# A change to a kernel

A Trainium2 kernel in raw Bass for eight cores. Each change is traced through the code before it is run; then its result is given, and at the end why.

## The inputs

From the reference program:

~~~python
kernel_name = 'mk_prb_d1_jaxref_1024_09bb2d'
def setup_inputs(seed: int = 0):
    np.random.seed(seed)
    _w = jnp.asarray
    def _L0_attn_setup():
        import jax, jax.numpy as jnp
        from jax import lax
        import numpy as np
        import math
        EMBED_DIM = 1024
        NUM_HEADS = 16
        REDUCTION = 2
        key = jax.random.key(seed)
        ks = jax.random.split(key, 11)
        B, N, C = (2, 4096, EMBED_DIM)
        s = 1.0 / math.sqrt(C)
        return {'x': jax.random.normal(ks[0], (B, N, C), jnp.float32), 'q_w': jax.random.normal(ks[1], (C, C), jnp.float32) * s, 'q_b': jax.random.normal(ks[2], (C,), jnp.float32) * s, 'k_w': jax.random.normal(ks[3], (C, C), jnp.float32) * s, 'k_b': jax.random.normal(ks[4], (C,), jnp.float32) * s, 'v_w': jax.random.normal(ks[5], (C, C), jnp.float32) * s, 'v_b': jax.random.normal(ks[6], (C,), jnp.float32) * s, 'conv_w': jax.random.normal(ks[7], (C, 1, 3), jnp.float32) * 0.5, 'conv_b': jax.random.normal(ks[8], (C,), jnp.float32) * 0.1, 'out_w': jax.random.normal(ks[9], (C, C), jnp.float32) * s, 'out_b': jax.random.normal(ks[10], (C,), jnp.float32) * s}
    _L0_attn_in = _L0_attn_setup()
    def _L0_ffn_setup():
        import jax, jax.numpy as jnp
        import numpy as np
        H = 1024
        I = 4096
        E = 4
        LN_EPS = 1e-12
        def _layer_norm(x, gamma, beta, eps=LN_EPS):
            mu = jnp.mean(x, axis=-1, keepdims=True)
            var = jnp.mean(jnp.square(x - mu), axis=-1, keepdims=True)
            return (x - mu) * jax.lax.rsqrt(var + eps) * gamma + beta
        key = jax.random.key(seed)
        ks = jax.random.split(key, 8)
        B, S = (4, 512)
        scale = 0.02
        return {'hidden_states': jax.random.normal(ks[0], (B, S, H), jnp.float32), 'W_router': jax.random.normal(ks[1], (H, E), jnp.float32) * scale, 'W1': jax.random.normal(ks[2], (E, H, I), jnp.float32) * scale, 'b1': jax.random.normal(ks[3], (E, I), jnp.float32) * scale, 'Wo': jax.random.normal(ks[4], (I, H), jnp.float32) * scale, 'bo': jax.random.normal(ks[5], (H,), jnp.float32) * scale, 'ln_gamma': jnp.ones((H,), jnp.float32), 'ln_beta': jnp.zeros((H,), jnp.float32)}
    _L0_ffn_in = _L0_ffn_setup()
    _d = {
        "L0_attn_x": _L0_attn_in["x"],
        "L0_attn_q_w": _L0_attn_in["q_w"],
        "L0_attn_q_b": _L0_attn_in["q_b"],
        "L0_attn_k_w": _L0_attn_in["k_w"],
        "L0_attn_k_b": _L0_attn_in["k_b"],
        "L0_attn_v_w": _L0_attn_in["v_w"],
        "L0_attn_v_b": _L0_attn_in["v_b"],
        "L0_attn_conv_w": _L0_attn_in["conv_w"],
        "L0_attn_conv_b": _L0_attn_in["conv_b"],
        "L0_attn_out_w": _L0_attn_in["out_w"],
        "L0_attn_out_b": _L0_attn_in["out_b"],
        "L0_ffn_W_router": _L0_ffn_in["W_router"],
        "L0_ffn_W1": _L0_ffn_in["W1"],
        "L0_ffn_b1": _L0_ffn_in["b1"],
        "L0_ffn_Wo": _L0_ffn_in["Wo"],
        "L0_ffn_bo": _L0_ffn_in["bo"],
        "L0_ffn_ln_gamma": _L0_ffn_in["ln_gamma"],
        "L0_ffn_ln_beta": _L0_ffn_in["ln_beta"],
    }
    _x0 = _d["L0_attn_x"]
    _d["L0_attn_x"] = jax.random.normal(jax.random.fold_in(jax.random.key(seed), 1), (16, 2048, 1024), dtype=_x0.dtype)
    del _x0
    return _d
~~~

## The kernel

This version passes the check below. Parts that the changes do not touch are left out, as marked.

~~~python
import numpy as np
import contextlib
import concourse.bass as bass
import concourse.mybir as mybir
from concourse.bass_utils import run_bass_kernel_spmd
F32 = mybir.dt.float32
BF16 = mybir.dt.bfloat16
I32 = mybir.dt.int32
U8 = mybir.dt.uint8
AF = mybir.ActivationFunctionType
ALU = mybir.AluOpType
AX = mybir.AxisListType
N_CORES = 8
D = 1024
CC = 8
NE = 4
NIS = 8
NH = 16
# ... lines 19 to 27 left out
class Emitter:
    def __init__(self):
        self.ops = {e: [] for e in ENGS}
    def emit(self, eng, fn, waits=(), incs=()):
        ws = tuple((s, v) for (s, v) in waits if v and v > 0)
        for s, k in incs:
            s.n += k
        self.ops[eng].append((fn, ws, tuple(incs)))
    def run(self, eng_name, eng):
        for fn, waits, incs in self.ops[eng_name]:
# ... lines 38 to 42 left out
def pack_inputs(inputs):
# ... lines 44 to 57 left out
    d["wr"] = f(wr.reshape(CC, 128, NE).transpose(1, 0, 2).reshape(128, CC * NE))
    w1 = np.asarray(inputs["L0_ffn_W1"], np.float32)
    d["w1"] = f(w1.reshape(NE, CC, 128, NIS, 512).transpose(0, 3, 2, 1, 4)
                .reshape(NE * NIS, 128, CC * 512))
    b1 = np.asarray(inputs["L0_ffn_b1"], np.float32)
    d["b1"] = f(b1.reshape(NE, 32, 128).transpose(0, 2, 1).reshape(NE * 128, 32))
    wo = np.asarray(inputs["L0_ffn_Wo"], np.float32)
    d["wo"] = f(wo.reshape(NIS, 4, 128, D).transpose(0, 2, 1, 3).reshape(NIS, 128, 4 * D))
# ... lines 66 to 75 left out
def build_nc(seq=2048, nb=2, debug=False):
    NT = seq // 128
    KEYS = seq // 2
    NKC = KEYS // 128
    NKB = max(1, KEYS // 512)
    NQB = seq // 512
    NTB = NQB
    XCOL = seq + 8
    nc = bass.Bass("TRN2", target_bir_lowering=False)
    x_d = nc.dram_tensor("x", [nb * seq, D], F32, kind="ExternalInput").ap()
    out_d = nc.dram_tensor("out", [nb * seq, D], F32, kind="ExternalOutput").ap()
    qwT_d = nc.dram_tensor("qwT", [128, CC * D], F32, kind="ExternalInput").ap()
    kwT_d = nc.dram_tensor("kwT", [128, CC * D], F32, kind="ExternalInput").ap()
    vwT_d = nc.dram_tensor("vwT", [128, CC * D], F32, kind="ExternalInput").ap()
    owT_d = nc.dram_tensor("owT", [128, CC * D], F32, kind="ExternalInput").ap()
    qb_d = nc.dram_tensor("qb", [128, CC], F32, kind="ExternalInput").ap()
    kb_d = nc.dram_tensor("kb", [128, CC], F32, kind="ExternalInput").ap()
    convw_d = nc.dram_tensor("convw", [128, CC * 3], F32, kind="ExternalInput").ap()
    convb_d = nc.dram_tensor("convb", [128, CC], F32, kind="ExternalInput").ap()
    wr_d = nc.dram_tensor("wr", [128, CC * NE], F32, kind="ExternalInput").ap()
    w1_d = nc.dram_tensor("w1", [NE * NIS, 128, CC * 512], F32, kind="ExternalInput").ap()
# ... lines 97 to 103 stand in the diff
    perm_d = nc.dram_tensor("perm_d", [n_slots, 1], I32, kind="Internal").ap()
    tri_d = nc.dram_tensor("tri", [128, 128], F32, kind="ExternalInput").ap()
    eye_d = nc.dram_tensor("eye", [128, 128], F32, kind="ExternalInput").ap()
    st = contextlib.ExitStack()
    def sb(name, shape, dt):
        return st.enter_context(nc.sbuf_tensor(name, shape, dt))
# ... lines 110 to 120 stand in the diff
    sWo = [mksem(f"sWo{i}") for i in range(NIS)]
    sB1 = [mksem(f"sB1_{i}") for i in range(2)]
    sXG = [mksem(f"sXG{i}") for i in range(2)]
    sXA = [mksem(f"sXA{i}") for i in range(2)]
    sYO = [mksem(f"sYO{i}") for i in range(2)]
    sRT, sRT2, sRT3 = mksem("sRT"), mksem("sRT2"), mksem("sRT3")
    sT = mksem("sT")
    sSC = mksem("sSC")
    sV = mksem("sV")
    sG = mksem("sG")
    E = Emitter()
# ... lines 132 to 137 left out
    perm = sb("perm", [128, n_slots // 128], I32)
    convw_sb = sb("convw_sb", [128, CC * 3], F32)
    convb_sb = sb("convb_sb", [128, CC], F32)
    wr_f = sb("wr_f", [128, CC * NE], F32)
    vb_bf = sb("vb_bf", [1, D], BF16)
    eye_bf = sb("eye_bf", [128, 128], BF16)
    onesq_bf = sb("onesq_bf", [128, 128], BF16)
    murstd = sb("murstd", [128, 2 * nb * NT], F32)
    masks_all = sb("masks_all", [128, nb * NT * NE], F32)
# ... lines 147 to 149 left out
    arena_ctx = contextlib.ExitStack()
    xnT = arena_ctx.enter_context(nc.sbuf_tensor("xnT", [128, CC, XCOL], BF16))
    arena = arena_ctx.enter_context(nc.sbuf_tensor("arena", [128, 6 * D], F32))
# ... lines 153 to 157 left out
    mark = {
# ... lines 159 to 167 left out
    def barrier(extra=()):
        t, sc, v = sT.n, sSC.n, sV.n
        for eng in ENGS:
            w = []
            if eng != "tensor":
                w.append((sT, t))
            if eng != "scalar":
                w.append((sSC, sc))
            if eng != "vector":
                w.append((sV, v))
            w += list(extra)
            E.emit(eng, None, waits=w)
    def startup():
        sctx = contextlib.ExitStack()
        for dst, src in [(eye_f, eye_d), (qb_sb, qb_d), (kb_sb, kb_d),
                         (convw_sb, convw_d), (convb_sb, convb_d), (wr_f, wr_d)]:
            E.emit("gpsimd", lambda g, d_=dst, s_=src: g.dma_start(d_[:, :], s_[:, :]),
                   incs=[(sCONST, 16)])
        E.emit("gpsimd", lambda g: g.dma_start(vb_bf[:, :], rows_d[4:5, :]), incs=[(sCONST, 16)])
        E.emit("gpsimd", lambda g: g.dma_start(eye_bf[:, :], eye_d[:, :]), incs=[(sCONST, 16)])
        ld_consts = sCONST.n
        mark["consts"] = ld_consts
        E.emit("vector", lambda v: v.memset(onesq_bf[:, :], 1.0))
        E.emit("vector", lambda v: v.memset(ones_f[:, :], 1.0))
        E.emit("vector", lambda v: v.memset(ones_bf[:, :], 1.0))
        E.emit("vector", lambda v: v.memset(xnT[:, :, 0:8], 0.0))
        E.emit("vector", lambda v: v.memset(cst[:, 0:1], LN1_EPS))
        E.emit("vector", lambda v: v.memset(cst[:, 1:2], LN2_EPS), incs=[(sV, 1)])
        mark["ones_v"] = sV.n
# ... lines 197 to 229 stand in the diff
        ptr0 = ctxA.enter_context(nc.psum_tensor(f"psA_tr0_{b}", [128, 128], F32))
        ptr1 = ctxA.enter_context(nc.psum_tensor(f"psA_tr1_{b}", [128, 128], F32))
        ps_r = ctxA.enter_context(nc.psum_tensor(f"psA_r_{b}", [128, 2 * NE], F32))
        xnT32 = ctxA.enter_context(nc.sbuf_tensor(f"xnT32_{b}", [128, CC, 128], F32))
        dump_t = ctxA.enter_context(nc.sbuf_tensor(f"dumpA_{b}", [128, D], F32))
        ptr = [ptr0, ptr1]
        m_masks_prev = 0
        m_masks_par = [0, 0]
        m_evac = [0] * (2 * CC)
        NTOT = nb * NT
        xsl = [arena[:, 0:2 * D], arena[:, 4 * D:6 * D]]
        xn = arena[:, 2 * D:4 * D]
# ... lines 242 to 255 left out
        def emit_load(k):
            par = k % 2
            g0 = b * NT + 2 * k
            E.emit("sync", lambda s, g_=g0, p_=par: s.dma_start(
                xsl[p_].rearrange("p (a d) -> p a d", a=2),
                x_d[g_ * 128:(g_ + 2) * 128, :].rearrange("(a p) d -> p a d", p=128)),
                waits=[(sV, m_xslot_free[par]), (sV, mark["arena_fin"]),
# ... lines 263 to 265 left out
        def emit_accums(k):
            par = k % 2
            so = 8 * par
            xb = xsl[par]
            for a in range(2):
                w0 = ([(sX[par], loads[k]), (sV, m_stats_free[par]),
                       (sV, mark["arena_fin"] if k < 2 else 0),
                       (sT, mark["xnT_free"] if k < 2 else 0)]
# ... lines 274 to 278 left out
                E.emit("scalar", lambda s, xb_=xb, a_=a, so_=so: s.activation(
                    dump_t[:, :], xb_[:, a_ * D:(a_ + 1) * D], AF.Square,
                    accum_out=stats[:, so_ + 2 + a_:so_ + 3 + a_]),
                    waits=[(sSC, sSC.n)], incs=[(sSC, 1)])
            ms0s[k] = sSC.n
        def emit_smalls_lnexp(k):
            par = k % 2
            so = 8 * par
            g0 = b * NT + 2 * k
            E.emit("vector", lambda v, so_=so, g_=g0: v.tensor_scalar(
                murstd[:, g_:g_ + 2], stats[:, so_:so_ + 2], 1.0 / D, None, op0=ALU.mult),
# ... lines 290 to 296 left out
            E.emit("vector", lambda v, so_=so, g_=g0: v.tensor_tensor(
                stats[:, so_ + 6:so_ + 8], murstd[:, g_:g_ + 2], murstd[:, g_:g_ + 2],
# ... lines 299 to 310 left out
            E.emit("scalar", lambda s, so_=so, g_=g0: s.activation(
                murstd[:, NTOT + g_:NTOT + g_ + 2], stats[:, so_ + 6:so_ + 8],
# ... lines 313 to 315 left out
        def emit_xn(k):
            par = k % 2
            g0 = b * NT + 2 * k
            xb = xsl[par]
            for a in range(2):
                E.emit("vector", lambda v, xb_=xb, a_=a, g_=g0 + a: v.tensor_scalar(
                    xn[:, a_ * D:(a_ + 1) * D], xb_[:, a_ * D:(a_ + 1) * D],
                    murstd[:, g_:g_ + 1], murstd[:, NTOT + g_:NTOT + g_ + 1],
                    op0=ALU.subtract, op1=ALU.mult),
# ... lines 325 to 336 stand in the diff
            t0 = 2 * k
            m_router_prev2 = 0
            last_tr = 0
            for a in range(2):
                t = t0 + a
                for cc in range(CC):
                    ci = a * CC + cc
                    tp = ci % 2
                    E.emit("tensor", lambda t_, cc_=cc, tp_=tp, a_=a: t_.transpose(
                        ptr[tp_][:, :], xn[:, a_ * D + cc_ * 128:a_ * D + (cc_ + 1) * 128],
                        eye_f[:, :]),
                        waits=[(sV, mxns[k]), (sV, m_evacV[ci - 2]),
                               (sT, mark["xnT_free"] if (k == 0 and ci == 0) else 0)],
# ... lines 350 to 352 left out
                    E.emit("vector", lambda v, cc_=cc, tp_=tp: v.tensor_copy(
                        xnT32[:, cc_, :], ptr[tp_][:, :]),
# ... lines 355 to 358 left out
                    E.emit("scalar", lambda s, cc_=cc, t_=t: s.copy(
                        xnT[:, cc_, 8 + t_ * 128:8 + (t_ + 1) * 128], xnT32[:, cc_, :]),
                        waits=[(sV, m_evacV[ci]),
                               (sT, mark["xnT_free"] if (k == 0 and ci == 0) else 0)],
                        incs=[(sSC, 1)])
                    m_evacS[ci] = sSC.n
                for cc in range(CC):
                    ci = a * CC + cc
                    w = [(sV, m_evacV[ci])]
                    if cc == 0:
                        w.append((sV, m_lgt_prev[0]))
                    E.emit("tensor", lambda t_, cc_=cc, a_=a, f_=(cc == 0), l_=(cc == CC - 1):
                           t_.matmul(ps_r[:, 4 * a_:4 * a_ + 4], xnT32[:, cc_, :],
                                     wr_f[:, cc_ * NE:(cc_ + 1) * NE], start=f_, stop=l_),
                           waits=w, incs=[(sT, 1)] if cc == CC - 1 else ())
# ... lines 374 to 381 left out
        def emit_masks(k):
# ... lines 383 to 385 left out
            g0 = b * NT + 2 * k
            mo = NE * g0
            mprev = 0
            for e in range(NE):
                js = [j for j in range(NE) if j != e]
                ops = [ALU.is_gt if j < e else ALU.is_ge for j in js]
                w0 = [(sV, mlgts[k]), (sV, mprev), (sSC, ms2s[k])]
                if k == 0 and e == 0:
                    w0.append((sT, mark["masksT_free"]))
                E.emit("vector", lambda v, e_=e, mo_=mo, j_=js[0], o_=ops[0]: v.tensor_tensor(
                    masks_all[:, mo_ + e_:mo_ + e_ + 5:4], lgt[:, e_:e_ + 5:4],
                    lgt[:, j_:j_ + 5:4], op=o_),
                    waits=w0)
                E.emit("vector", lambda v, e_=e, so_=so, j_=js[1], o_=ops[1]: v.tensor_tensor(
                    stats[:, so_ + 4:so_ + 6], lgt[:, e_:e_ + 5:4],
                    lgt[:, j_:j_ + 5:4], op=o_))
                E.emit("vector", lambda v, e_=e, so_=so, j_=js[2], o_=ops[2]: v.tensor_tensor(
                    stats[:, so_ + 6:so_ + 8], lgt[:, e_:e_ + 5:4],
                    lgt[:, j_:j_ + 5:4], op=o_),
# ... lines 405 to 418 left out
        for kpair in range(NP):
            if kpair == 0:
                emit_load(0)
                emit_accums(0)
            emit_smalls_lnexp(kpair)
            if kpair + 1 < NP:
                emit_load(kpair + 1)
                emit_accums(kpair + 1)
            emit_xn(kpair)
# ... lines 428 to 441 stand in the diff
        v_sb = ctx.enter_context(nc.sbuf_tensor(f"v{b}", [128, NKC, NH, 65], BF16))
        wslot = ctx.enter_context(nc.sbuf_tensor(f"wslot{b}", [128, CC * D], BF16))
# ... lines 444 to 450 stand in the diff
            return sQW.n
        m_conv = 0
        for cc in range(CC):
            t1 = xnT[:, cc, 7:7 + 2 * (KEYS - 1) + 1:2]
            t2 = xnT[:, cc, 8:8 + 2 * (KEYS - 1) + 1:2]
            t3 = xnT[:, cc, 9:9 + 2 * (KEYS - 1) + 1:2]
            E.emit("vector", lambda v, t_=t1, cc_=cc: v.tensor_scalar(
                ar_fa[:, 0:KEYS], t_, convw_sb[:, 3 * cc_:3 * cc_ + 1], None, op0=ALU.mult),
                waits=[(sSC, m_A), (sV, mark["arena_fin"]), (sV, m_conv)],
                incs=[(sV, 1)])
            mvc = sV.n
            E.emit("vector", lambda v, t_=t2, cc_=cc: v.scalar_tensor_tensor(
                ar_fb[:, 0:KEYS], t_, convw_sb[:, 3 * cc_ + 1:3 * cc_ + 2], ar_fa[:, 0:KEYS],
                op0=ALU.mult, op1=ALU.add),
                waits=[(sV, mvc)], incs=[(sV, 1)])
            mvc = sV.n
            E.emit("vector", lambda v, t_=t3, cc_=cc: v.scalar_tensor_tensor(
                ar_fa[:, 0:KEYS], t_, convw_sb[:, 3 * cc_ + 2:3 * cc_ + 3], ar_fb[:, 0:KEYS],
                op0=ALU.mult, op1=ALU.add),
                waits=[(sV, mvc)], incs=[(sV, 1)])
            mvc = sV.n
            E.emit("vector", lambda v, cc_=cc: v.tensor_scalar(
                xdT[:, cc_, :], ar_fa[:, 0:KEYS], convb_sb[:, cc_:cc_ + 1], None, op0=ALU.add),
# ... lines 474 to 476 left out
        with (nc.psum_tensor(f"psC0{b}", [128, 512], F32) as pc0,
              nc.psum_tensor(f"psC1{b}", [128, 512], F32) as pc1):
# ... lines 479 to 482 left out
            for oc in range(CC):
                for tb in range(NQB):
                    pp = kmm % 2
                    kmm += 1
                    for cc in range(CC):
                        w = [(sQW, mq), (sSC, m_A), (sSC, m_ev[pp])] if cc == 0 else []
                        E.emit("tensor", lambda t_, oc_=oc, tb_=tb, cc_=cc, pp_=pp: t_.matmul(
# ... lines 490 to 493 left out
                            waits=w, incs=[(sT, 1)] if cc == CC - 1 else ())
# ... lines 495 to 502 left out
            for oc in range(CC):
                for kb in range(NKB):
# ... lines 505 to 507 left out
                    for cc in range(CC):
                        w = [(sQW, mk_), (sV, m_conv_all), (sSC, m_ev[pp])] if cc == 0 else []
                        E.emit("tensor", lambda t_, oc_=oc, kb_=kb, cc_=cc, pp_=pp, kl=klen:
# ... lines 511 to 514 left out
                               waits=w, incs=[(sT, 1)] if cc == CC - 1 else ())
# ... lines 516 to 523 left out
            E.emit("vector", lambda v: v.memset(v_sb[:, :, :, 64:65], 1.0),
                   waits=[(sV, mark["attn_free"])], incs=[(sV, 1)])
# ... lines 526 to 561 left out
        with (nc.psum_tensor(f"psS0{b}", [128, 1024], F32) as ps_s0,
              nc.psum_tensor(f"psS1{b}", [128, 1024], F32) as ps_s1,
              nc.psum_tensor(f"psOT0{b}", [128, 512], F32) as ps_ot0,
              nc.psum_tensor(f"psOT1{b}", [128, 512], F32) as ps_ot1,
              nc.psum_tensor(f"psOT2{b}", [128, 512], F32) as ps_ot2,
              nc.psum_tensor(f"psBC{b}", [128, 512], F32) as ps_bc):
# ... lines 568 to 602 left out
            def sigma_recip(pend):
                (pqb, ph_), pr = pend
                sl = (pqb * NH + ph_) % 2
                E.emit("vector", lambda v, r_=pr, sl_=sl: v.reciprocal(
                    rrows[sl_], ring[r_][64:65, :]),
                    waits=[(sT, m_ot[(pqb, ph_)]), (sT, m_bcpar[sl])], incs=[(sV, 1)])
                m_recip[(pqb, ph_)] = sV.n
            def sigma_rest(pend):
                nonlocal m_rcbc, m_otp_free
                (pqb, ph_), pr = pend
                sl = (pqb * NH + ph_) % 2
# ... lines 614 to 631 left out
            def load_xt(gt):
                px = gt % 2
                E.emit("sync", lambda s, gt_=gt, px_=px: s.dma_start(
                    ar_xbuf[px_], x_d[b * seq + gt_ * 128:b * seq + (gt_ + 1) * 128, :]),
                    waits=[(sV, m_xt_done.get(gt - 2, 0))], incs=[(sX[px], 16)])
# ... lines 637 to 679 left out
            for qb in range(NQB):
                for h in range(NH):
                    hp_, hh = h // 2, h % 2
                    eoff = (h % 2) * NKC * 512
                    for pair in range(NKC // 2):
# ... lines 685 to 689 left out
                        for j in range(2):
                            w = []
                            if j == 0:
                                if gp >= 2:
                                    w.append((sSC, pair_exp[gp - 2]))
                                else:
                                    w.append((sSC, m_kqv_sc))
                                    w.append((sV, m_v_done))
                            E.emit("tensor", lambda t_, hp2=hp_, hh2=hh, p_=pair, qb_=qb, par_=spar, j_=j:
                                   t_.matmul(ps_s[par_][:, j_ * 512:(j_ + 1) * 512],
                                             kT[64 * hh2:64 * (hh2 + 1), hp2,
                                                (2 * p_ + j_) * 128:(2 * p_ + j_ + 1) * 128],
# ... lines 702 to 710 left out
                            waits=we, incs=[(sSC, 1)])
                        m_exp[((qb, h), pair)] = sSC.n
                        pair_exp[gp] = sSC.n
                    if pend is not None:
                        sigma_recip(pend)
                    if pend2 is not None:
                        sigma_rest(pend2)
                        if pend2[0][1] == NH - 1:
# ... lines 719 to 732 stand in the diff
    TILE = 256
    NJ = (NTOK + NE * (TILE - 1)) // TILE
    NSL = NJ * (TILE // 128)
    NW1SLOT = 6
    def route():
        barrier()
        ctx = contextlib.ExitStack()
        def rsb(name, shape, dt=F32):
            return ctx.enter_context(nc.sbuf_tensor("rt_" + name, shape, dt))
        NTT = nb * NT
        NM = NTT * NE
# ... lines 744 to 748 left out
        cnt = rsb("cnt", [128, 4 * NE])
        cnti = rsb("cnti", [128, NE], I32)
# ... lines 751 to 754 left out
        zero = rsb("zero", [128, D])
        jio = rsb("jio", [1, NJ], I32)
        jf = rsb("jf", [1, 3 * NJ])
        pp = ctx.enter_context(nc.psum_tensor("rt_ps", [128, NM], F32))
        pt = ctx.enter_context(nc.psum_tensor("rt_pt", [128, NM], F32))
        def dve(fn, waits=()):
            E.emit("vector", fn, waits=list(waits) + [(sV, sV.n)], incs=[(sV, 1)])
# ... lines 762 to 767 left out
        E.emit("gpsimd", lambda g: g.iota(jio[:, :], [[1, NJ]], base=0, channel_multiplier=0),
               incs=[(sG, 1)])
        m_jio = (sG, sG.n)
        dve(lambda v: v.memset(onesf[:, :], 1.0))
        dve(lambda v: v.memset(fill[:, :], NTOK))
        m_fill = dve(lambda v: v.memset(zero[:, :], 0.0))
        E.emit("sync", lambda s: s.dma_start(perm_d.rearrange("(p t) o -> p (t o)", p=128), fill[:, :]),
               waits=[m_fill], incs=[(sRT2, 16)])
        E.emit("sync", lambda s: s.dma_start(xn_d[NTOK:NTOK + 128, :], zero[:, :]),
# ... lines 777 to 782 stand in the diff
        E.emit("tensor", lambda t: t.matmul(pt[:, :], onesf[:, :], masks_all[:, :], start=True, stop=True),
               waits=[m_fill], incs=[(sT, 1)])
        m_pt = (sT, sT.n)
        dve(lambda v: v.tensor_copy(pre[:, :], pp[:, :]), [m_pt])
        dve(lambda v: v.tensor_copy(tot[:, :], pt[:, :]))
        dve(lambda v: v.tensor_copy(cum[0][:, :], tot[:, :]))
        cur, sh = 0, 1
        while sh < NTT:
            w = sh * NE
            dve(lambda v, a=cur, w_=w: v.tensor_copy(cum[1 - a][:, 0:w_], cum[a][:, 0:w_]))
            dve(lambda v, a=cur, w_=w: v.tensor_tensor(
                cum[1 - a][:, w_:], cum[a][:, w_:], cum[a][:, 0:NM - w_], op=ALU.add))
            cur, sh = 1 - cur, 2 * sh
        inc = cum[cur]
        last = NM - NE
        SH = TILE.bit_length() - 1
        dve(lambda v: v.tensor_scalar(cnt[:, 0:NE], inc[:, last:NM], float(TILE - 1), None, op0=ALU.add))
        dve(lambda v: v.tensor_copy(cnti[:, :], cnt[:, 0:NE]))
        dve(lambda v: v.tensor_scalar(cnti[:, :], cnti[:, :], SH, None, op0=ALU.arith_shift_right))
        dve(lambda v: v.tensor_copy(cnt[:, NE:2 * NE], cnti[:, :]))
        dve(lambda v: v.memset(cnt[:, 2 * NE:2 * NE + 1], 0.0))
        for e in range(1, NE):
            dve(lambda v, e_=e: v.tensor_tensor(
                cnt[:, 2 * NE + e_:2 * NE + e_ + 1], cnt[:, 2 * NE + e_ - 1:2 * NE + e_],
                cnt[:, NE + e_ - 1:NE + e_], op=ALU.add))
        dve(lambda v: v.tensor_scalar(cnt[:, 3 * NE:4 * NE], cnt[:, 2 * NE:3 * NE], float(TILE), None, op0=ALU.mult))
        dve(lambda v: v.tensor_tensor(pre[:, :], pre[:, :], inc[:, :], op=ALU.add))
        dve(lambda v: v.tensor_tensor(pre[:, :], pre[:, :], tot[:, :], op=ALU.subtract))
        for e in range(NE):
            dve(lambda v, e_=e: v.tensor_scalar(
                pre[:, e_:NM:NE], pre[:, e_:NM:NE], cnt[:, 3 * NE + e_:3 * NE + e_ + 1], None, op0=ALU.add))
        dve(lambda v: v.tensor_tensor(pre[:, :], pre[:, :], masks_all[:, :], op=ALU.mult))
        dve(lambda v: v.tensor_reduce(posf[:, 0:NTT], pre.rearrange("p (t e) -> p t e", e=NE), axis=AX.X, op=ALU.add))
# ... lines 816 to 819 left out
        dve(lambda v: v.tensor_tensor(posf[:, 2 * NTT:3 * NTT], posf[:, 2 * NTT:3 * NTT], posf[:, 0:NTT], op=ALU.add))
        dve(lambda v: v.tensor_scalar(posf[:, 2 * NTT:3 * NTT], posf[:, 2 * NTT:3 * NTT], float(NSL), None, op0=ALU.mult))
        dve(lambda v: v.tensor_tensor(posf[:, 2 * NTT:3 * NTT], posf[:, 2 * NTT:3 * NTT], posf[:, NTT:2 * NTT], op=ALU.add))
        m_adr = dve(lambda v: v.tensor_copy(posi[:, 0:NTT], posf[:, 2 * NTT:3 * NTT]))
        dve(lambda v: v.tensor_copy(jf[:, 0:NJ], jio[:, :]), [m_jio])
        dve(lambda v: v.tensor_scalar(jf[:, NJ:2 * NJ], jf[:, 0:NJ], cnt[0:1, 2 * NE + 1:2 * NE + 2], None, op0=ALU.is_ge))
        for e in range(2, NE):
            dve(lambda v, e_=e: v.tensor_scalar(
                jf[:, 2 * NJ:3 * NJ], jf[:, 0:NJ], cnt[0:1, 2 * NE + e_:2 * NE + e_ + 1], None, op0=ALU.is_ge))
            dve(lambda v: v.tensor_tensor(jf[:, NJ:2 * NJ], jf[:, NJ:2 * NJ], jf[:, 2 * NJ:3 * NJ], op=ALU.add))
        mark["texp"] = dve(lambda v: v.tensor_copy(texp[:, :], jf[:, NJ:2 * NJ]))
        for t in range(NTT):
            E.emit("gpsimd", lambda g, t_=t: g.indirect_dma_start(
                perm_d[:, :], bass.IndirectOffsetOnAxis(posi[:, t_:t_ + 1], 0), tok[:, t_:t_ + 1], None),
                waits=[m_adr, m_tok, m_filled] if t == 0 else [], incs=[(sRT3, 16)])
        E.emit("sync", lambda s: s.dma_start(perm[:, :], perm_d.rearrange("(p t) o -> p (t o)", p=128)),
               waits=[(sRT3, sRT3.n)], incs=[(sRT, 16)])
        mark["perm"] = (sRT, sRT.n)
# ... lines 838 to 845 stand in the diff
            return ctx.enter_context(nc.sbuf_tensor("ff_" + name, shape, dt))
# ... lines 847 to 853 stand in the diff
        xa = fsb("xa", [128, 2, D], F32)
        b1t = fsb("b1t", [128, 2, 32], F32)
        gam = fsb("gam", [128, D], F32)
        bet = fsb("bet", [128, D], F32)
        bo = fsb("bo", [128, D], F32)
        mv = fsb("mv", [128, 2, 2], F32)
        bst = fsb("bst", [128, 2, 12], F32)
        rsd = fsb("rsd", [128, 4], F32)
        mhalf = fsb("mhalf", [128, 2], F32)
        py = ctx.enter_context(nc.psum_tensor("ff_py", [128, 4, 512], F32))
        pu = [ctx.enter_context(nc.psum_tensor(f"ff_pu{i}", [128, 2, TILE], F32)) for i in range(3)]
        ptr = ctx.enter_context(nc.psum_tensor("ff_pt", [128, CC, 128], BF16))
        def row_bc(i):
            return rows_d[i:i + 1, :].broadcast_to([128, D])
        E.emit("sync", lambda s: s.dma_start(gam[:, :], row_bc(0)), incs=[(sROW, 16)])
        E.emit("sync", lambda s: s.dma_start(bet[:, :], row_bc(1)), incs=[(sROW, 16)])
        E.emit("sync", lambda s: s.dma_start(bo[:, :], row_bc(3)), incs=[(sROW, 16)])
        E.emit("sync", lambda s: s.dma_start(xa[:, 0, :], row_bc(2)), incs=[(sROW, 16)])
        m_rows = (sROW, sROW.n)
        E.emit("vector", lambda v: v.tensor_tensor(bet[:, :], bet[:, :], xa[:, 0, :], op=ALU.add),
               waits=[m_rows], incs=[(sV, 1)])
        m_bet = (sV, sV.n)
# ... lines 876 to 883 stand in the diff
        pu_free = [None, None, None]
        def by_expert(s, table, base, rows, step):
            q = s.alloc_register()
            s.reg_mul(q, ereg[0], step)
            s.reg_add(q, q, base)
            at = s.snap(q, donate=True, min_val=base, max_val=(NE - 1) * step + base)
            view = table[0:rows, :]
            return q, bass.AP(tensor=view.tensor, offset=at, ap=view.ap)
# ... lines 892 to 899 left out
            return s.reg_load(ereg[0], texp[0:1, j:j + 1])
        def load_w1(k):
            j, i = divmod(k, NIS)
            sl = k % NW1SLOT
            if i == 0:
                E.emit("sync", lambda s, j_=j: read_expert(s, j_), waits=[mark["texp"]] if j == 0 else [])
                E.emit("sync", lambda s, j_=j: dyn_load(
                    s, b1t[:, j_ % 2, :].bitcast(U8), b1_d.bitcast(U8), 0, 128 * 128),
# ... lines 908 to 914 stand in the diff
        def gather_x(j):
            for a in range(2):
                E.emit("gpsimd", lambda g, j_=j, a_=a: g.indirect_dma_start(
                    xr[:, j_ % 2, a_, :], None, xn_d[:, :],
                    bass.IndirectOffsetOnAxis(perm[:, 2 * j_ + a_:2 * j_ + a_ + 1], 0)),
                    waits=[xr_free[(j - 2, a)]] if j >= 2 else [], incs=[(sXG[j % 2], 16)])
            xr_ld[j] = (sXG[j % 2], sXG[j % 2].n)
        def gather_a(j, a):
            w = [xa_free[(j - 1, a)]] if j >= 1 else [m_bet]
            E.emit("gpsimd", lambda g, j_=j, a_=a: g.indirect_dma_start(
                xa[:, a_, :], None, xa_d[:, :],
# ... lines 926 to 956 stand in the diff
                r = upg[0] % 3
                upg[0] += 1
                w = [w1_ld[k], tev[(j, 1)]] if h == 0 else []
                if pu_free[r]:
                    w.append(pu_free[r])
                for q in range(2):
                    ic = 2 * h + q
                    for cc in range(CC):
                        E.emit("tensor", lambda t, r_=r, q_=q, ic_=ic, c=cc, j_=j, sl=k % NW1SLOT: t.matmul(
                            pu[r_][:, q_, :], w1[:, sl, c * 512 + ic_ * 128:c * 512 + (ic_ + 1) * 128],
                            xg[:, j_ % 2, c, :], start=(c == 0), stop=(c == CC - 1)),
                            waits=w if (q == 0 and cc == 0) else [],
                            incs=[(sT, 1)] if (q == 1 and cc == CC - 1) else [])
                m = (sT, sT.n)
                u_done[(j, i)] = m
                for q in range(2):
                    ic = 2 * h + q
                    w = [m] if q == 0 else []
                    if q == 0 and h == 0:
                        w.append(b1_ld[j])
                        if k >= 3:
                            w.append(d_done[divmod(k - 3, NIS)])
                    E.emit("scalar", lambda s, r_=r, q_=q, ic_=ic, i_=i, j_=j, k_=k: s.activation(
                        it[:, k_ % 3, ic_, :], pu[r_][:, q_, :], AF.Gelu,
                        bias=b1t[:, j_ % 2, i_ * 4 + ic_:i_ * 4 + ic_ + 1]),
                        waits=w, incs=[(sSC, 1)] if q == 1 else [])
                gel[(j, i, h)] = (sSC, sSC.n)
                pu_free[r] = (sSC, sSC.n)
            if k + NW1SLOT < NJ * NIS:
                load_w1(k + NW1SLOT)
        def down(j, i):
            k = j * NIS + i
            for a in range(2):
                for oh in range(2):
                    for ic in range(4):
                        w = []
                        if a == 0 and oh == 0 and ic == 0:
                            w = [gel[(j, i, 1)]]
                            if j == 0:
                                w.append(wo_ld[i])
                        if i == 0 and ic == 0 and j >= 1:
                            w.append(yev[(j - 1, a, oh)])
                        E.emit("tensor", lambda t, a_=a, o=oh, ic_=ic, i_=i, k_=k: t.matmul(
                            py[:, 2 * a_ + o, :], it[:, k_ % 3, ic_, a_ * 128:(a_ + 1) * 128],
                            wo[:, i_, ic_ * D + o * 512:ic_ * D + (o + 1) * 512],
                            start=(i_ == 0 and ic_ == 0), stop=(i_ == NIS - 1 and ic_ == 3)),
                            waits=w, incs=[(sT, 1)] if (a == 1 and oh == 1 and ic == 3) else [])
            d_done[(j, i)] = (sT, sT.n)
        def finish(j):
            p = j % 2
            def v1(fn, waits=()):
                E.emit("vector", fn, waits=waits, incs=[(sV, 1)])
                return (sV, sV.n)
            for a in range(2):
                for oh in range(2):
                    w = [d_done[(j, NIS - 1)], m_rows] if (a == 0 and oh == 0) else []
                    if j >= 2 and oh == 0:
                        w.append((sYO[p], sc_out[(j - 2, a)]))
                    yev[(j, a, oh)] = v1(lambda v, a_=a, o=oh, p_=p: v.tensor_tensor(
                        yb[:, p_, a_, o * 512:(o + 1) * 512], py[:, 2 * a_ + o, :],
                        bo[:, o * 512:(o + 1) * 512], op=ALU.add), w)
            for a in range(2):
                y = yb[:, p, a, :]
                x = xr[:, p, a, :]
                m = v1(lambda v, y_=y, x_=x: v.tensor_tensor(y_, y_, x_, op=ALU.add), [yev[(j, a, 1)]])
                xr_free[(j, a)] = m
                for q in range(2):
                    v1(lambda v, y_=y, a_=a, q_=q: v.bn_stats(
                        bst[:, a_, 6 * q_:6 * q_ + 6], y_[:, q_ * 512:(q_ + 1) * 512]), [m])
                m = v1(lambda v, a_=a: v.bn_aggr(mv[:, a_, :], bst[:, a_, :]), [(sV, sV.n)])
                m = v1(lambda v, a_=a: v.tensor_scalar(rsd[:, a_:a_ + 1], mv[:, a_, 1:2], LN2_EPS, None, op0=ALU.add), [m])
                E.emit("gpsimd", lambda g, a_=a: g.tensor_tensor(
                    rsd[:, 2 + a_:3 + a_], rsd[:, a_:a_ + 1], mhalf[:, a_:a_ + 1], op=ALU.pow),
                    waits=[m, m_half], incs=[(sG, 1)])
                rs[a] = (sG, sG.n)
            for a in range(2):
                y = yb[:, p, a, :]
                m = v1(lambda v, y_=y, a_=a: v.tensor_scalar(
                    y_, y_, mv[:, a_, 0:1], rsd[:, 2 + a_:3 + a_], op0=ALU.subtract, op1=ALU.mult), [rs[a]])
                m = v1(lambda v, y_=y: v.tensor_tensor(y_, y_, gam[:, :], op=ALU.mult), [m])
                m = v1(lambda v, y_=y: v.tensor_tensor(y_, y_, bet[:, :], op=ALU.add), [m])
                m = v1(lambda v, y_=y, a_=a: v.tensor_tensor(y_, y_, xa[:, a_, :], op=ALU.add), [m, xa_ld[(j, a)]])
                xa_free[(j, a)] = m
                E.emit("gpsimd", lambda g, y_=y, j_=j, a_=a: g.indirect_dma_start(
                    out_d[:, :], bass.IndirectOffsetOnAxis(perm[:, 2 * j_ + a_:2 * j_ + a_ + 1], 0), y_, None,
                    bounds_check=NTOK - 1, oob_is_err=False), waits=[m], incs=[(sYO[p], 16)])
                sc_out[(j, a)] = sYO[p].n
                if j + 1 < NJ:
                    gather_a(j + 1, a)
# ... lines 1046 to 1063 stand in the diff
                if i == 0 and j >= 1:
                    down(j - 1, NIS - 1)
# ... lines 1066 to 1082 stand in the diff
    E.emit("sync", None, waits=[(sYO[0], sYO[0].n), (sYO[1], sYO[1].n)])
    with nc.Block() as blk:
        blk.sync(lambda e: E.run("sync", e))
        blk.scalar(lambda e: E.run("scalar", e))
        blk.vector(lambda e: E.run("vector", e))
        blk.tensor(lambda e: E.run("tensor", e))
        blk.gpsimd(lambda e: E.run("gpsimd", e))
    st.close()
    nc.finalize()
    return nc
def kernel(**inputs):
    x = np.asarray(inputs["L0_attn_x"], dtype=np.float32)
    seq = int(x.shape[1])
    nb = x.shape[0] // N_CORES
    packed = pack_inputs(inputs)
    nc = build_nc(seq=seq, nb=nb)
    in_maps = []
    for c in range(N_CORES):
        m = dict(packed)
        m["x"] = np.ascontiguousarray(x[c * nb:(c + 1) * nb].reshape(nb * seq, D))
        in_maps.append(m)
    res = run_bass_kernel_spmd(nc, in_maps, core_ids=list(range(N_CORES)))
    outs = [np.asarray(res.results[c]["out"]).reshape(nb, seq, D) for c in range(N_CORES)]
# ... lines 1106 to 1109 left out
~~~

## The check

Each version is built for the chip and then run in the instruction-level simulator with its race detector on. The run must end, and the outputs must be finite and agree with the reference within bounds. A version can fail by a data race, a semaphore race, a deadlock, NaN or inf, wrong values, a read of memory that it has not written, or a refusal by the build. The simulator fills memory that was never written with NaN and refuses most reads of bytes that still belong to an earlier tile.

## Change 1, to the kernel above

~~~diff
--- before.py
+++ after.py
@@ -97,7 +97,8 @@
     b1_d = nc.dram_tensor("b1", [NE * 128, 32], F32, kind="ExternalInput").ap()
     wo_d = nc.dram_tensor("wo", [NIS, 128, 4 * D], F32, kind="ExternalInput").ap()
     rows_d = nc.dram_tensor("rows", [5, D], F32, kind="ExternalInput").ap()
-    scrW1 = nc.dram_tensor("scrW1", [NE * NIS * 128, CC * 1024], U8, kind="Internal").ap()
+    scrW1 = nc.dram_tensor("scrW1", [NE * NIS * 128, CC * 512], BF16, kind="Internal").ap()
+    xnb_d = nc.dram_tensor("xnb_d", [nb * seq + 128, D], BF16, kind="Internal").ap()
     xn_d = nc.dram_tensor("xn_d", [nb * seq + 128, D], F32, kind="Internal").ap()
     xa_d = nc.dram_tensor("xa_d", [nb * seq + 128, D], F32, kind="Internal").ap()
     n_slots = (nb * seq + NE * 255) // 256 * 256
@@ -110,11 +111,12 @@
     def mksem(name):
         return Sem(st.enter_context(nc.semaphore(name)), name)
     sCONST = mksem("sCONST")
-    sCAST = [mksem(f"sCAST{i}") for i in range(2)]
-    sCSTO = [mksem(f"sCSTO{i}") for i in range(2)]
+    sCAST = mksem("sCAST")
     sQW = mksem("sQW")
     sX = [mksem(f"sX{i}") for i in range(2)]
     sXN = [mksem("sXN")]
+    sXNB = mksem("sXNB")
+    sXB = [mksem(f"sXB{i}") for i in range(3)]
     sROW = mksem("sROW")
     sOU = [mksem(f"sOU{i}") for i in range(2)]
     sW1 = [mksem(f"sW1_{i}") for i in range(6)]
@@ -197,33 +199,16 @@
         sctx.close()
         return (0, 0)
     n_scr_total = startup()
-    cast_ctx = contextlib.ExitStack()
-    cslot = cast_ctx.enter_context(nc.sbuf_tensor("castslot", [128, 2, 1024], BF16))
-    mark["scr_pieces"] = {}
-    cast_state = {"chain": [(sCSTO[0], 0), (sCSTO[1], 0)], "idx": 0, "ops": []}
-    for piece in range(NE * NIS):
-        for half in range(4):
-            sl = half % 2
-            srcap = w1_d[piece, :, half * 1024:(half + 1) * 1024]
-            dstap = scrW1[piece * 128:(piece + 1) * 128, half * 2048:(half + 1) * 2048]
-            cast_state["ops"].append((piece, sl, srcap, dstap))
-    def drain_cast(k):
-        ops, chain = cast_state["ops"], cast_state["chain"]
+    cast_state = {"idx": 0}
+    def drain_cast(k, after=()):
         for _ in range(k):
-            if cast_state["idx"] >= len(ops):
+            piece = cast_state["idx"]
+            if piece >= NE * NIS:
                 return
-            piece, sl, srcap, dstap = ops[cast_state["idx"]]
             cast_state["idx"] += 1
-            E.emit("gpsimd", lambda g, sl_=sl, s_=srcap: g.dma_start(
-                cslot[:, sl_, :], s_),
-                waits=[chain[sl], (sCONST, mark["consts"])], incs=[(sCAST[sl], 16)])
-            mld = sCAST[sl].n
-            E.emit("sync", lambda s, sl_=sl, d_=dstap: s.dma_start(
-                d_, cslot[:, sl_, :].bitcast(U8)),
-                waits=[(sCAST[sl], mld)], incs=[(sCSTO[sl], 16)])
-            chain[sl] = (sCSTO[sl], sCSTO[sl].n)
-            if cast_state["idx"] % 4 == 0:
-                mark["scr_pieces"][piece] = (chain[0], chain[1])
+            E.emit("gpsimd", lambda g, p_=piece: g.dma_start(
+                scrW1[p_ * 128:(p_ + 1) * 128, :], w1_d[p_, :, :]),
+                waits=list(after), incs=[(sCAST, 16)])
     def phaseA(b):
         barrier(extra=[(sCONST, mark["consts"])])
         ctxA = contextlib.ExitStack()
@@ -325,12 +310,16 @@
                     waits=[(sSC, ms2s[k]) if a == 0 else (sV, 0),
                            (sT, trd.get(k - 1, 0)) if a == 0 else (sV, 0),
                            (sV, mark["arena_fin"] if k < 2 else 0),
-                           (sXN[0], sXN[0].n)],
+                           (sXN[0], sXN[0].n), (sXNB, sXNB.n)],
                     incs=[(sV, 1)])
             E.emit("sync", lambda s, g_=g0: s.dma_start(
                 xn_d[g_ * 128:(g_ + 2) * 128, :].rearrange("(a p) d -> p a d", p=128),
                 xn.rearrange("p (a d) -> p a d", a=2)),
                 waits=[(sV, sV.n)], incs=[(sXN[0], 16)])
+            E.emit("gpsimd", lambda g, g_=g0: g.dma_start(
+                xnb_d[g_ * 128:(g_ + 2) * 128, :].rearrange("(a p) d -> p a d", p=128),
+                xn.rearrange("p (a d) -> p a d", a=2)),
+                waits=[(sV, sV.n)], incs=[(sXNB, 16)])
             mxns[k] = sV.n
             m_xslot_free[par] = mxns[k]
         def emit_tr(k):
@@ -428,14 +417,12 @@
             if kpair >= 1:
                 emit_masks(kpair - 1)
             emit_tr(kpair)
-            if b == 0:
-                drain_cast(3)
         emit_masks(NP - 1)
         ctxA.close()
         mark["A_sc"] = sSC.n
         mark["A_v"] = sV.n
     def phaseC(b, n_scr_total):
-        barrier(extra=[(sXN[0], sXN[0].n)])
+        barrier(extra=[(sXN[0], sXN[0].n), (sXNB, sXNB.n)])
         ctx = contextlib.ExitStack()
         qT = ctx.enter_context(nc.sbuf_tensor(f"qT{b}", [128, CC, seq], BF16))
         kT = ctx.enter_context(nc.sbuf_tensor(f"kT{b}", [128, CC, KEYS], BF16))
@@ -444,7 +431,6 @@
         ctx2 = contextlib.ExitStack()
         xdT = ctx2.enter_context(nc.sbuf_tensor(f"xdT{b}", [128, CC, KEYS], BF16))
         m_A = mark["A_sc"]
-        dc = drain_cast if b == 0 else (lambda k: None)
         def load_w(src):
             E.emit("gpsimd", lambda g_, s_=src: g_.dma_start(wslot[:, :], s_[:, :]),
                    waits=[(sT, mark["wslot"])], incs=[(sQW, 16)])
@@ -719,14 +705,14 @@
                             emit_outproj(pend2[0][0])
                     pend2 = pend
                     pend = ((qb, h), take_slot())
-                    dc(3)
+                    if h % 4 == 1:
+                        drain_cast(1, after=[(sT, sT.n)])
             for pair in range(NKC // 2):
                 emit_ot_pair(pend, pair)
             sigma_recip(pend)
             sigma_rest(pend2)
             sigma_rest(pend)
             emit_outproj(NQB - 1)
-            dc(100000)
             mark["wslot"] = sT.n
         ctx.close()
     NTOK = nb * seq
@@ -777,6 +763,9 @@
                waits=[m_fill], incs=[(sRT2, 16)])
         E.emit("sync", lambda s: s.dma_start(xa_d[NTOK:NTOK + 128, :], zero[:, :]),
                waits=[m_fill], incs=[(sRT2, 16)])
+        E.emit("sync", lambda s: s.dma_start(
+            xnb_d[NTOK:NTOK + 128, :], zero[:, 0:D // 2].bitcast(BF16)),
+            waits=[m_fill], incs=[(sRT2, 16)])
         m_filled = (sRT2, sRT2.n)
         E.emit("tensor", lambda t: t.matmul(pp[:, :], tri[:, :], masks_all[:, :], start=True, stop=True),
                waits=[m_tri, (sV, mark["A_v"])], incs=[(sT, 1)])
@@ -838,8 +827,7 @@
         E.emit("vector", None, waits=[mark["perm"]])
         ctx.close()
     def ffn():
-        barrier(extra=[mark["perm"], (sCAST[0], sCAST[0].n), (sCAST[1], sCAST[1].n),
-                       (sCSTO[0], sCSTO[0].n), (sCSTO[1], sCSTO[1].n),
+        barrier(extra=[mark["perm"], (sCAST, sCAST.n), (sXNB, sXNB.n),
                        (sXN[0], sXN[0].n), (sOU[0], sOU[0].n), (sOU[1], sOU[1].n)])
         ctx = contextlib.ExitStack()
         def fsb(name, shape, dt):
@@ -847,7 +835,7 @@
         wo = fsb("wo", [128, NIS, 4 * D], BF16)
         w1 = fsb("w1", [128, NW1SLOT, CC * 512], BF16)
         xr = fsb("xr", [128, 2, 2, D], F32)
-        xb = fsb("xb", [128, 2, D], BF16)
+        xb = fsb("xb", [128, 3, 2, D], BF16)
         xg = fsb("xg", [128, 2, CC, TILE], BF16)
         it = fsb("it", [128, 3, 4, TILE], BF16)
         yb = fsb("yb", [128, 2, 2, D], F32)
@@ -876,8 +864,8 @@
         E.emit("vector", lambda v: v.memset(mhalf[:, :], -0.5), incs=[(sV, 1)])
         m_half = (sV, sV.n)
         u_done, d_done, t_done = {}, {}, {}
-        tev, gel, cast, yev, xr_free, xa_free, rs = {}, {}, {}, {}, {}, {}, {}
-        w1_ld, b1_ld, xr_ld, xa_ld = {}, {}, {}, {}
+        tev, gel, yev, xr_free, xa_free, rs = {}, {}, {}, {}, {}, {}
+        w1_ld, b1_ld, xr_ld, xa_ld, xb_ld = {}, {}, {}, {}, {}
         ereg = {}
         wo_ld = {}
         upg = [0]
@@ -908,7 +896,7 @@
                     waits=[gel[(j - 2, NIS - 1, 1)]] if j >= 2 else [], incs=[(sB1[j % 2], 16)])
                 b1_ld[j] = (sB1[j % 2], sB1[j % 2].n)
             E.emit("sync", lambda s, i_=i, sl_=sl: dyn_load(
-                s, w1[:, sl_, :].bitcast(U8), scrW1, i_ * 128 * CC * 1024, NIS * 128 * CC * 1024),
+                s, w1[:, sl_, :].bitcast(U8), scrW1.bitcast(U8), i_ * 128 * CC * 1024, NIS * 128 * CC * 1024),
                 waits=[u_done[divmod(k - NW1SLOT, NIS)]] if k >= NW1SLOT else [],
                 incs=[(sW1[sl], 16)])
             w1_ld[k] = (sW1[sl], sW1[sl].n)
@@ -926,31 +914,29 @@
                 bass.IndirectOffsetOnAxis(perm[:, 2 * j_ + a_:2 * j_ + a_ + 1], 0)),
                 waits=w, incs=[(sXA[a], 16)])
             xa_ld[(j, a)] = (sXA[a], sXA[a].n)
-        def cast_x(j):
+        def gather_b(j):
             for a in range(2):
-                w = [xr_ld[j]] if a == 0 else []
-                if j >= 1:
-                    w.append(t_done[(j - 1, a)])
-                E.emit("vector", lambda v, j_=j, a_=a: v.tensor_copy(xb[:, a_, :], xr[:, j_ % 2, a_, :]),
-                       waits=w, incs=[(sV, 1)])
-                cast[(j, a)] = (sV, sV.n)
-        def transpose_x(j):
-            for a in range(2):
-                w = [cast[(j, a)]]
-                prev = tev.get((j, 0)) if a == 1 else tev.get((j - 1, 1))
-                if prev:
-                    w.append(prev)
-                for cc in range(CC):
-                    E.emit("tensor", lambda t, a_=a, c=cc: t.transpose(
-                        ptr[:, c, :], xb[:, a_, c * 128:(c + 1) * 128], eye_bf[:, :]),
-                        waits=w if cc == 0 else [], incs=[(sT, 1)] if cc == CC - 1 else [])
-                t_done[(j, a)] = (sT, sT.n)
-                w = [t_done[(j, a)]]
-                if j >= 2:
-                    w.append(u_done[(j - 2, NIS - 1)])
-                E.emit("vector", lambda v, j_=j, a_=a: v.tensor_copy(
-                    xg[:, j_ % 2, :, a_ * 128:(a_ + 1) * 128], ptr[:, :, :]), waits=w, incs=[(sV, 1)])
-                tev[(j, a)] = (sV, sV.n)
+                E.emit("gpsimd", lambda g, j_=j, a_=a: g.indirect_dma_start(
+                    xb[:, j_ % 3, a_, :], None, xnb_d[:, :],
+                    bass.IndirectOffsetOnAxis(perm[:, 2 * j_ + a_:2 * j_ + a_ + 1], 0)),
+                    waits=[t_done[(j - 3, a)]] if j >= 3 else [], incs=[(sXB[j % 3], 16)])
+            xb_ld[j] = (sXB[j % 3], sXB[j % 3].n)
+        def transpose_x(j, a):
+            w = [xb_ld[j]]
+            prev = tev.get((j, 0)) if a == 1 else tev.get((j - 1, 1))
+            if prev:
+                w.append(prev)
+            for cc in range(CC):
+                E.emit("tensor", lambda t, j_=j, a_=a, c=cc: t.transpose(
+                    ptr[:, c, :], xb[:, j_ % 3, a_, c * 128:(c + 1) * 128], eye_bf[:, :]),
+                    waits=w if cc == 0 else [], incs=[(sT, 1)] if cc == CC - 1 else [])
+            t_done[(j, a)] = (sT, sT.n)
+            w = [t_done[(j, a)]]
+            if j >= 2:
+                w.append(u_done[(j - 2, NIS - 1)])
+            E.emit("vector", lambda v, j_=j, a_=a: v.tensor_copy(
+                xg[:, j_ % 2, :, a_ * 128:(a_ + 1) * 128], ptr[:, :, :]), waits=w, incs=[(sV, 1)])
+            tev[(j, a)] = (sV, sV.n)
         def up(j, i):
             k = j * NIS + i
             for h in range(2):
@@ -1046,18 +1032,19 @@
             if j + 2 < NJ:
                 gather_x(j + 2)
         sc_out = {}
-        gather_x(0)
+        for j in range(3):
+            gather_b(j)
         for k in range(NW1SLOT):
             load_w1(k)
         for i in range(NIS):
             E.emit("gpsimd", lambda g, i_=i: g.dma_start(wo[:, i_, :], wo_d[i_, :, :]), incs=[(sWo[i], 16)])
             wo_ld[i] = (sWo[i], sWo[i].n)
-            if i == 0:
-                gather_x(1)
+            if i < 2:
+                gather_x(i)
+                gather_a(0, i)
         for a in range(2):
-            gather_a(0, a)
-        cast_x(0)
-        transpose_x(0)
+            transpose_x(0, a)
+        gather_b(3)
         for j in range(NJ):
             for i in range(NIS):
                 up(j, i)
@@ -1066,17 +1053,16 @@
                     finish(j - 1)
                 elif i >= 1:
                     down(j, i - 1)
-                if i == 4 and j + 1 < NJ:
-                    cast_x(j + 1)
-                    transpose_x(j + 1)
+                if i in (4, 6) and j + 1 < NJ:
+                    transpose_x(j + 1, (i - 4) // 2)
+                if i == 6 and j + 4 < NJ:
+                    gather_b(j + 4)
         down(NJ - 1, NIS - 1)
         finish(NJ - 1)
         ctx.close()
     for b in range(nb):
         phaseA(b)
         phaseC(b, n_scr_total)
-        if b == 0:
-            cast_ctx.close()
     arena_ctx.close()
     route()
     ffn()
~~~

### Trace

1. Hunks in order.
- DRAM: `scrW1` becomes BF16 [4096, 4096]; new `xnb_d` BF16 [4224, 1024].
- Semaphores: one `sCAST`, no `sCSTO`, new `sXNB`, new `sXB[0..2]`.
- Cast: `castslot` is gone; `drain_cast` issues one DRAM-to-DRAM cast per piece.
- Phase A: `xn` gains an `sXNB` wait and a gpsimd cast store to `xnb_d`. `drain_cast(3)` is removed.
- Phase C: the barrier adds `sXNB`; `dc` is removed; `drain_cast(1)` runs at `h % 4 == 1`.
- Route: a zero pad is written to `xnb_d`.
- FFN barrier: new semaphore set.
- FFN buffers: `xb` grows to [128, 3, 2, D]; `load_w1` reads `scrW1.bitcast(U8)`.
- FFN functions: `cast_x` is removed, `gather_b` is added, `transpose_x` works per half.
- Prologue and loop calls are reordered. `cast_ctx.close()` is removed.

2. Are all 32 pieces cast? `NQB` = 4, and h = 1, 5, 9, 13 gives 4 calls per `qb`, so 16 per batch. The call is no longer limited to b = 0, so nb = 2 gives 32 = `NE * NIS`. The last index is 31 and row 4095 is the last one written. `sCAST.n` = 512. Its only wait is the full total in the FFN barrier, so several casts in flight sharing it do no harm. The barrier runs on every engine, sync included, before `load_w1` reads.

3. Is the cast DMA legal? The source is F32 [128, 4096] and the destination is BF16 [128, 4096], issued from gpsimd. The Trainium skill's DMA page ties casts to the software generator on GpSimd, which this is. The removed `sCONST` wait guarded nothing that this DMA reads, since `w1_d` is an external input.

4. Does the dynamic offset still fit? A row of 4096 BF16 is 8192 bytes, equal to `CC * 1024`. The base `i*128*8192` and step `8*128*8192` count U8 elements after the bitcast. `b1_d.bitcast(U8)` feeds the same helper: 128 rows of 32 floats give 16384 = 128*128. The units agree.

5. Can `xn` be overwritten under the new store? For k = 0, both `tensor_scalar` instructions increment `sV`, then the gpsimd store waits `(sV, sV.n)` and adds 16 to `sXNB`. For k = 1 both writers wait `sXNB` ≥ 16; at k = 7 of b = 0 they wait 112. Each store is issued only after its writers saw the preceding total, so stores never overlap on the semaphore. The phase C barrier waits for 128 and then 256 before the arena is reused. Source and destination are both [128, 2, 1024]. This closes on `(sXN[0], sXN[0].n), (sXNB, sXNB.n)`.

6. Pad rows: `zero[:, 0:512].bitcast(BF16)` gives 1024 BF16 columns for a BF16 destination, so the sync queue performs no cast. `m_filled` is taken afterwards and includes it. `perm` depends on the scatters, whose first wait includes `m_filled`, so pad reads follow that write.

7. Does FFN space hold? In KiB: `wo` 64, `w1` 48, `xr` 16, `xb` 12, `xg` 8, `it` 6, `yb` 16, `xa` 8, three rows 12, `b1t` 0.25 and small tiles, about 190.4. The printed permanent tiles add about 4. Some permanent tiles are left out, so an exact total cannot be formed, but about 13 KiB remain below 208.

8. `xb` rotation. `gather_b(0..2)` fill slots 0, 1, 2, each semaphore reaching 32. `gather_b(3)` is emitted after both `transpose_x(0, a)` and waits `t_done[(0, a)]`. At j = 0, i = 6, `transpose_x(1, 1)` precedes `gather_b(4)`, which needs `t_done[(1, a)]`: present. In the middle, j = 8 issues `gather_b(12)` into slot 0 after tile 9. `NJ` = 5116 // 256 = 19, so j = 14 issues `gather_b(18)` and j = 17 transposes tile 18.
Can a later gather satisfy an earlier wait on `sXB`? `gather_b(3)` is held by `t_done[(0, 0)]`, behind PE's full wait for 32. The second half's wait for 32 is then already met. No.

9. `ptr` and `xg`. Half 1 waits `tev[(j, 0)]`, and half 0 waits `tev[(j - 1, 1)]`, so `ptr` is evacuated between uses. The copy into `xg` waits `u_done[(j - 2, 7)]`. `up` waits `tev[(j, 1)]`, and on the in-order Vector stream it follows the half-0 copy, whose completion PE already required before transposing half 1. Tile j+1 goes to the other `xg` parity. Nothing is wrong there.

10. Deadlock? Each new wait uses a count already formed at emission, `drain_cast`'s `(sT, sT.n)` included. Emission order is therefore a valid execution order for all queues.

11. The removed block carried waits. `cast_x` had `w = [xr_ld[j]] if a == 0 else []`, Vector's wait on `sXG`. Who waits on `sXG` now? `gather_x` still writes `xr[:, j_ % 2, a_, :]` and records `xr_ld[j]`. The reader is in `finish`:
`v.tensor_tensor(y_, y_, x_, op=ALU.add), [yev[(j, a, 1)]]`, with `x = xr[:, p, a, :]`.
`yev` waits `d_done[(j, 7)]`, `m_rows` and, from j = 2, `sYO[p]`. None is `sXG`. The new `transpose_x` waits `xb_ld[j]`, a different semaphore and buffer. After the change no printed line consumes `xr_ld`.

12. Could another path order the gather before that read? Take tile 4. `gather_x(4)` is the last action of `finish(2)`, at j = 3, i = 0, and writes `xr` slot 0. `finish(4)` reads it at j = 5, i = 0.
- The `xa_ld` wait for tile 4 is placed after the `xr` add. Vector's earlier `xa_ld` for tile 3 belongs to a gather issued before `gather_x(4)`.
- `sYO[0]` in `finish(4)` covers the scatter of tile 2, also issued earlier.
- PE's `xb_ld[5]`, consumed at j = 4, belongs to `gather_b(5)`, issued at j = 1.
- The `pow` results on `sG` show only that GpSimd had issued the DMA. The DMA page warns that issue is not completion and names the completion semaphore as the author's ordering.

So even counting strongly ordered increments of later DMAs, no later-issued DMA is awaited before this read. The gather's write and Vector's read of `xr` are unordered.

13. The reverse side is guarded: `gather_x(j + 2)` waits `xr_free[(j, a)]`. The fault is write-then-read only. The gather has roughly two tiles of matmul time to land, so the numbers may well be right, and stale or unwritten bytes are unlikely to be met. The missing edge exists on every schedule.

14. Weighing. Cast counts, offsets, the `xn` hold, pad rows, `xb` rotation and the order of waits all close. The remaining fault is the unordered `xr` access left by removing `cast_x`. The race detector should report a DMA write into `xr` against Vector's add in `finish`, before any value comparison matters. The forecast is a data race.

Verdict before the run: it fails with a data race (chance of passing: 4 in 100).

### Result

The version failed with a data race.

~~~text
RaceCondition: Single-core race (core 0)
READ(ff_xr) without proper synchronization with prior op WRITE(ff_xr) that updates sXG0 to 48, but this READ only waited on sXG0 >= 32. The prior op is SDMA packets on SWDGE queue 0 (qPoolDynamic) engines 0,1,2,3,4,5,6,7,8,9,10,11,12,13,14,15 (#124 on engine 0).
Prior Instruction I-25846 :  PL DMACopy out=[dt.float32@ff_xr_set:[[4096, 128], [1, 1024]]] in=[dt.float32@xn_d_set:[[1024, 4224], [1, 1024]], dt.int32@perm_set+4:[[38, 128], [1, 1]], R[Pool_last_index]] queue=qPoolDynamic mode=Copy oob_is_err=True cce_op=AluOpType.bypass single_packet=False ant_dge_precooked=False  update:S[sXG0]+=16
Current Instruction I-8589 : DVE TensorTensor out=[dt.float32@ff_yb_set:[[4096, 128], [1, 1024]]] in=[dt.float32@ff_yb_set:[[4096, 128], [1, 1024]], dt.float32@ff_xr_set:[[4096, 128], [1, 1024]]] op=AluOpType.add  update:S[sV]++1
~~~

## Trying a fix

Steps 11 and 12 found this. `perm_set+4` is column 4, so I-25846 is tile 2's half 0 from `gather_x(2)`, raising `sXG0` to 48; I-8589 is the `xr` add in `finish(2)`. The add must wait for `xr_ld[j]`, here 64, at the only printed reader.

~~~diff
--- before.py
+++ after.py
@@ -1005,5 +1005,5 @@
                 y = yb[:, p, a, :]
                 x = xr[:, p, a, :]
-                m = v1(lambda v, y_=y, x_=x: v.tensor_tensor(y_, y_, x_, op=ALU.add), [yev[(j, a, 1)]])
+                m = v1(lambda v, y_=y, x_=x: v.tensor_tensor(y_, y_, x_, op=ALU.add), [yev[(j, a, 1)], xr_ld[j]])
                 xr_free[(j, a)] = m
                 for q in range(2):
~~~

Both adds now wait for the total that covers both gathers of their tile. `gather_x(j + 2)` follows `xr_free[(j, 0)]`, so its increments come after the counted ones. `gather_x(j)` is emitted before `finish(j)`, so no cycle of waits arises, and no buffer grows. The remaining risk is a second fault that the race report hid, perhaps in `xb`, `xnb_d` or the unprinted lines; steps 5, 8 and 9 found those paths closed. Chance of passing: 90 in 100.

The patched version passed the check.

The run confirms that waiting for `xr_ld[j]` orders both halves' gathers before the adds; the patched version was not run on a chip. The patch cures the fault and keeps the whole change. Half 0's add now also waits for half 1's gather, and half 1's wait repeats one already met. The first `yev` instruction of `finish` could carry the wait too, but it would hold back the copy out of `py`.

## Why change 1 failed

The rule that decides the case comes from the Trainium skill's DMA page: a kernel's means of ordering a read after a DMA's write is to wait for the DMA's full completion count. Before the change, the wait in `cast_x` stood earlier in Vector's own stream than the add in `finish(j)`, so it protected that add as well. A chip lacks the edge too and may add stale rows. The long slack may hide this; not run.

The trace in hindsight. The forecast was right, by the right cause. Step 11 decided it, by following the wait deleted with `cast_x` to the `xr` add in `finish`. Step 12 looked for another path among the DMAs that GpSimd issues and rightly found none.

Step 12 worked tile 4, while the message stops at tile 2. Tiles 0 and 1 are likely covered by the later `wo` loads that PE awaits in `down`, since their gathers precede those loads on GpSimd. Step 12's sentence that no later-issued DMA is awaited before the read is false as written: it left out the sync queue's `w1` loads, some of which are emitted after the gather and awaited by PE in `up` before the read. The result shows that they do not order tile 2's pair. Recounted and holding: 512 on `sCAST`, 112 on `sXNB` at k = 7, `NJ` = 19, `gather_b(18)` at j = 14.

The patched version differs from the failing one only in the added wait, so the closings on casts, `xb` rotation, pad rows and space stand in the simulator. Step 7 rested partly on left-out tiles.

To carry over. When a change deletes an instruction that reads a DMA-filled buffer, list the semaphore waits it carried and check that each remaining reader of that buffer, on whichever engine, is still ordered after the DMA, by its own wait for the full count or by one that it follows.
